# Talking-heads attention with layer norm and soft mixture-of-experts, four batches

A Trainium2 kernel in raw Bass, and a series of changes to it. Each change is traced through the code, then its result is given.

For each batch the kernel walks 256 query tiles: PE computes scores into `psS`, DVE takes row maxima, ACT exponentiates into `pr`, and ACT, DVE and Pool split the result into fp16 parts `ph` and `pl`. Two tiles later PE's `turn` mixes the heads into `psP`, ACT and DVE copy that into `PT`, and after every eight tiles PE's `output` accumulates four pieces into `psO`. The row tail (output projection, layer norm, router logits and softmax) runs through `psM`, spread over numbered slots of the next iteration. Each engine runs its own program, on PE, ACT, DVE and Pool unrolled within a batch, and ordered by counting semaphores whose wait values are computed from the tile index `T`, the group `Gd` or the row `R`. Many counts start at one, which is the extra `+ 1` in their waits.

## The inputs

The reference program's inputs, by name, type and shape:

~~~text
L0_attn_x: float32 [4, 2048, 256]
L0_attn_Wqkv: float32 [768, 256]
L0_attn_bqkv: float32 [768]
L0_attn_Wpre: float32 [16, 16]
L0_attn_Wpost: float32 [16, 16]
L0_attn_Wout: float32 [256, 256]
L0_attn_bout: float32 [256]
L0_ffn_ln_gamma: float32 [256]
L0_ffn_ln_beta: float32 [256]
L0_ffn_mu: float32 [256, 16, 16]
L0_ffn_scale: float32 [1]
L0_ffn_w1: float32 [16, 256, 64]
L0_ffn_b1: float32 [16, 64]
L0_ffn_w2: float32 [16, 64, 256]
L0_ffn_b2: float32 [16, 256]
~~~

## The kernel

This version passes the check below. Parts that the changes do not touch are left out, as marked.

~~~python
from contextlib import ExitStack
import math
import concourse.bass as bass
from concourse import mybir
import numpy as np
F32 = mybir.dt.float32
F32R = mybir.dt.float32r
F16 = mybir.dt.float16
I32 = mybir.dt.int32
ALU = mybir.AluOpType
ACT = mybir.ActivationFunctionType
X = mybir.AxisListType.X
P = 128
B, N, DIM = 4, 2048, 256
H, HD = 16, 16
HALF = HD // 2
KT = DIM // P
QI = P // H
HQ = QI // 2
HP = P // 2
TI = 16
NIT = N // (TI * QI)
TG = 8
GI = TG * QI
JT = N // P
NC = 4
CW = N // NC
JC = JT // NC
JH = JT // 2
LC = 3
NL = LC * CW
N2 = N // 2
GQ = H // 4
E, S, HID = 16, 16, 64
ES = E * S
EP = E // 2
PSCALE = 1024.0
LIFT = 14
RLIFT = 24
MDROP = PSCALE * 2.0 ** -RLIFT
ASCALE, KSCALE = 256.0, 16.0
SSCALE = 1.0 / (ASCALE * KSCALE)
LN_EPS = 1e-5
NORM_EPS2 = 1e-24
MAGIC = 1597463007.0
LOW = -3.0e38
NEWTON = 3
PE_SLOT = dict(y=3, turn_u=11, logits=12, turn_c=15)
ACT_SLOT = dict(turn_u=11, weigh=13, turn_c=15)
DVE_SLOT = dict(residual=4, stats=4, seed1=5, centre=6, norm1=8, norm2=8, squares=8, seed2=9,
                keep=12, weigh=13, combine=14)
POOL_SLOT = dict(bias=1, root1=6, root2=10)
def seq_layer(nc, x, xT, wqk, wv, bqk, bv, wpre, wpost, imask, wout, bout, gamma, beta, mu, scale,
              w1, b1, w2, b2, cos_t, sin_t, ident_d, out):
    ctx = ExitStack()
    with ctx:
        def sb(name, shape, dt=F32):
            return ctx.enter_context(nc.sbuf_tensor(name, shape, dt))
        def sem(name):
            return ctx.enter_context(nc.semaphore(name))
        d_x1 = nc.dram_tensor("d_x1", (B, NIT, P, DIM), F32).ap()
        d_xn = nc.dram_tensor("d_xn", (B, NIT, P, DIM), F32).ap()
        d_lg = nc.dram_tensor("d_lg", (B, NIT, P, ES), F32).ap()
        d_ct = nc.dram_tensor("d_ct", (B, NIT, P, KT, P), F32).ap()
        big = sb("big", [P, JT * H * GI])
        PT = big[:, :].bitcast(F16).rearrange("p (j g s i) -> p j g s i", j=JT, g=H, s=2)
        KH = sb("KH", [P, KT, N], F16)
        KL = sb("KL", [P, KT, N], F16)
        V = sb("V", [P, JT, H, 2, HD], F16)
        Q = sb("Q", [P, KT, N])
        AH = sb("AH", [P, TG, KT, P], F16)
        AL = sb("AL", [P, TG, KT, P], F16)
# ... lines 73 to 128 left out
        def part(n):
            nonlocal o
            v = big[:, o:o + n]
            o += n
            return v
# ... lines 134 to 143 left out
        XN = part(JT * (DIM + 1)).rearrange("p (r d) -> p r d", r=JT)
        LG = part(JT * ES).rearrange("p (r e) -> p r e", r=JT)
        CT = part(JT * ES).rearrange("p (r e) -> p r e", r=JT)
        MB = part(ES)
# ... lines 148 to 150 left out
        SO = part(KT * DIM).rearrange("p (k d) -> p k d", k=KT)
        HB = part(EP * S).rearrange("p (a s) -> p a s", a=EP)
# ... lines 153 to 159 left out
        psS = ctx.enter_context(nc.psum_tensor("psS", [P, NC, CW], F32))
        psP = ctx.enter_context(nc.psum_tensor("psP", [P, 2, CW], F32))
        psO = ctx.enter_context(nc.psum_tensor("psO", [P, CW], F32))
        psM = ctx.enter_context(nc.psum_tensor("psM", [P, CW], F32))
# ... lines 164 to 224 left out
        FROM_ONE = [s_A, s_nb, s_f, s_tot, s_rec, s_r0, s_rp, s_rh, s_rl, s_pl, s_plg, s_D, s_F, s_y, s_mx, s_exp, s_ph,
# ... lines 226 to 229 left out
        CONSTS = [(wpre_s[:, :], wpre), (wpost_s[0:HP, :], wpost_2), (wpost_s[HP:P, :], wpost_2),
# ... lines 231 to 234 left out
        def apart(e):
            e.sem_inc(s_carry, 1)
        def barrier(e, k):
            e.drain().then_inc(s_gone, 1)
            e.wait_ge(s_gone, 5 * k)
            apart(e)
        MEET = 3
        LEAD = TG - 1
        NW = 8 * NEWTON + 1
        MP_MAXT, MP_MB, MP_SLOTS = 1, 2, 3
        MP_SIT, MP_H, MP_SO = 4, 5, 6
        MP = 6 + JT
        MD_CM, MD_DG = 1, 2
        MD_MB = 3
        MD_SUB = 4
        MD_REC, MD_SI, MD_SIT, MD_HB, MD_HZ, MD_SO = 9, 10, 11, 12, 13, 14
        MD_ROW = MD_SO
        MD_OUT = MD_ROW + 2 * JT + 1 + 3 + 4 * NEWTON
        MD = MD_OUT + 4
        MA = 6
        @block.sync
        def _(sp):
            for dst, src in CONSTS:
                sp.dma_start(dst, src).then_inc(s_const, 16)
            def tables():
                sp.dma_start(wqk_s, wqk).then_inc(s_w, 16)
                sp.dma_start(wv_s, wv).then_inc(s_w, 16)
                sp.dma_start(cos_s, cos_t).then_inc(s_w, 16)
                sp.dma_start(sin_s, sin_t).then_inc(s_w, 16)
            tables()
            barrier(sp, 1)
            with sp.Fori(0, B) as b:
# ... lines 267 to 271 left out
                def row_load(r):
                    R = b * NIT + r
                    sp.wait_ge(s_xb, R + 1)
                    sp.dma_start(xr[:, :], x[b][r]).then_inc(s_xr, 16)
                def row_stores(r):
                    R = b * NIT + r
# ... lines 278 to 285 left out
                def moe_rows(r0, r1):
                    sp.dma_start(LG[:, r0:r1, :], d_lg[b][r0:r1].rearrange("r p e -> p r e")).then_inc(s_ld, 16)
                    sp.dma_start(XN[:, r0:r1, 0:DIM], d_xn[b][r0:r1].rearrange("r p d -> p r d")).then_inc(s_ld, 16)
                    sp.dma_start(CT[:, r0:r1, :], d_ct[b][r0:r1].rearrange("r p k n -> p r (k n)"))\
                      .then_inc(s_ldc, 16)
                    sp.dma_start(X1[:, r0:r1, :], d_x1[b][r0:r1].rearrange("r p d -> p r d")).then_inc(s_ldc, 16)
# ... lines 292 to 294 left out
                row_load(NIT - 1)
                tiles = (b + 1) * (NIT * TI)
                sp.wait_ge(s_F, (b + 1) * (2 * NIT * NC) + NC)
                sp.wait_ge(s_A, tiles * 4 + 1)
# ... lines 299 to 319 left out
        def _(g):
# ... lines 321 to 325 left out
            with g.Fori(0, B) as b:
# ... lines 327 to 344 left out
                def mixq(it, t, fresh):
                    T = (b * NIT + it) * TI + t
                    if not fresh:
                        g.wait_ge(s_S, T * NC - (TG - 1) * NC)
                    g.wait_ge(s_A, T * 4 + 1)
                    for h in range(2):
                        i0 = it * (TI * QI) + (t * QI + h * HQ)
                        v = at[:, :, h * HP:(h + 1) * HP].rearrange("p k (g i) -> p k g i", g=H)
                        apart(g)
                        g.tensor_tensor(v, Q[:, :, bass.ds(i0, HQ)].unsqueeze(2).broadcast_to([P, KT, H, HQ]),
                                        wpre_q[:, :].unsqueeze(1).unsqueeze(3).broadcast_to([P, KT, H, HQ]),
                                        ALU.mult).then_inc(s_A, 1)
                def mixq_high(it, t):
                    T = (b * NIT + it) * TI + t
                    g.wait_ge(s_A, T * 4 + 2 + 1)
                    apart(g)
                    g.tensor_copy(AH[:, t % TG, :, :], at[:, :, :]).then_inc(s_A, 1)
                def mixq_low(it, t):
                    T = (b * NIT + it) * TI + t
                    g.wait_ge(s_A, T * 4 + 3 + 1)
                    g.tensor_tensor(AL[:, t % TG, :, :], at[:, :, :], AH[:, t % TG, :, :],
                                    ALU.subtract).then_inc(s_A, 1)
                def add_bias(r):
                    R = b * NIT + r
                    g.wait_ge(s_xr, R * 16 + 16)
                    g.wait_ge(s_t1, R + 1)
                    g.tensor_tensor(xb[:, :], xr[:, :], bout_s[:, :], ALU.add).then_inc(s_xb, 1)
                def newton(r, n0, n1, v, y, z, last):
                    R = b * NIT + r
                    for n in range(n0, n1):
                        g.wait_ge(s_nw, R * NW + n + 1)
                        m = (n - 4 * NEWTON) % 4 if n >= 4 * NEWTON else n % 4
                        if n == last:
                            g.tensor_tensor(z, y, scale_s[:, :], ALU.mult).then_inc(s_nw, 1)
# ... lines 379 to 382 left out
                        elif m == 2:
                            apart(g)
                            g.tensor_scalar(z, z, -0.5, 1.5, ALU.mult, ALU.add).then_inc(s_nw, 1)
                        else:
                            g.tensor_tensor(y, y, z, ALU.mult).then_inc(s_nw, 1)
                def root1(r, n0, n1):
                    if n0 == 0:
                        g.wait_ge(s_seed, b * NIT + r + 1)
                    newton(r, n0, n1, vr[:, :], yr[:, :], zr[:, :], -1)
                def root2(r, n0, n1):
                    if n0 == 0:
                        g.wait_ge(s_sq, b * NIT + r + 1)
                    newton(r, 4 * NEWTON + n0, 4 * NEWTON + n1, vq[:, :], yq[:, :], zq[:, :], NW - 1)
                def roots(t, r, place):
                    if r is None:
                        return
                    k = t - POOL_SLOT["root1"]
                    if 0 <= k < 2:
                        a0, a1 = ((0, 2), (2, 3), (3, 5), (5, 6))[place]
                        root1(r, 6 * k + a0, 6 * k + a1)
                    k = t - POOL_SLOT["root2"]
                    if 0 <= k < 2:
                        a0, a1 = ((0, 2), (2, 3), (3, 5), (5, 6))[place]
                        root2(r, 6 * k + a0, 6 * k + a1)
                        if k == 1 and place == 3:
                            root2(r, 12, 13)
                def low(T, t, early):
                    g.wait_ge(s_ph, T * 2 + 2 + 1)
                    if not early:
                        g.wait_ge(s_D, (T - 1) * 2 + 1)
                    g.tensor_tensor(pl[:, t % 2, NL:N], pr[:, t % 2, NL:N], ph[:, t % 2, NL:N],
                                    ALU.subtract).then_inc(s_plg, 1)
                def total(T, t):
                    p = t % 2
                    g.wait_ge(s_exp, T * 2 + 2 + 1)
                    g.wait_ge(s_f, T + 1 + 1)
                    apart(g)
                    g.tensor_scalar(tot[:, p:p + 1], sums[:, p, 0:1], f0[:, p:p + 1], sums[:, p, 1:2],
                                    ALU.mult, ALU.add).then_inc(s_tot, 1)
                def first_half(T, t):
                    p = t % 2
                    g.wait_ge(s_rec, T + 1 + 1)
                    g.tensor_tensor(rr[:, p, 0:1], rr[:, p, 1:2], f0[:, p:p + 1], ALU.mult).then_inc(s_r0, 1)
                def post(T, t):
                    g.wait_ge(s_r0, T + 1 + 1)
                    g.wait_ge(s_rl, T + 1)
                    apart(g)
                    g.tensor_tensor(rp[:, :, :], rt[:, :].unsqueeze(1).broadcast_to([P, 2, HP]),
                                    rr[:, t % 2, :].unsqueeze(2).broadcast_to([P, 2, HP]), ALU.mult).then_inc(s_rp, 1)
                def post_high(T, t, early):
                    g.wait_ge(s_rp, T + 1 + 1)
                    if not early:
                        g.wait_ge(s_D, (T - 3) * 2 + 1)
                    apart(g)
                    g.tensor_copy(rh[:, t % 4, :, :], rp[:, :, :]).then_inc(s_rh, 1)
                def post_low(T, t):
                    g.wait_ge(s_rh, T + 1 + 1)
                    g.tensor_tensor(rl[:, t % 4, :, :], rp[:, :, :], rh[:, t % 4, :, :],
                                    ALU.subtract).then_inc(s_rl, 1)
                def slot(it, t, first, work, live=True):
                    T = (b * NIT + it) * TI + t
                    one = not (first and t < 1)
                    t_1 = (t - 1) % TI
                    if one:
                        total(T - 1, t_1)
                    if live:
                        mixq(it, t + LEAD, first and t + LEAD < TG)
                    roots(t, work, 0)
                    if one:
                        first_half(T - 1, t_1)
                        post(T - 1, t_1)
                    if live:
                        mixq_high(it, t + LEAD)
                    if one:
                        post_high(T - 1, t_1, first and t < 5)
                    if live:
                        mixq_low(it, t + LEAD)
                    if one:
                        post_low(T - 1, t_1)
                    roots(t, work, 1)
                    if one:
                        low(T - 1, t_1, first and t < 3)
                    roots(t, work, 2)
                    if work is not None and t == POOL_SLOT["bias"]:
                        add_bias(work)
                    roots(t, work, 3)
                for t in range(LEAD):
                    mixq(0, t, True)
                    mixq_high(0, t)
                    mixq_low(0, t)
                for t in range(TI):
                    slot(0, t, True, None)
                for it in range(1, NIT - 1):
                    for t in range(TI):
                        slot(it, t, False, it - 1)
                for t in range(TI):
                    slot(NIT - 1, t, False, NIT - 2, t + LEAD < TI)
                slot(NIT, 0, False, None, False)
                add_bias(NIT - 1)
                root1(NIT - 1, 0, 4 * NEWTON)
                root2(NIT - 1, 0, 4 * NEWTON + 1)
                barrier(g, b * MEET + 3)
                barrier(g, b * MEET + 4)
        @block.scalar
        def _(a):
            barrier(a, 1)
            with a.Fori(0, B) as b:
                for c in range(NC):
                    for f in range(4):
# ... lines 492 to 495 left out
                        a.activation(raw[c % 2][:, f, :], psS[:, f, :], ACT.Identity,
                                     bias=bqk_s[:, f:f + 1]).then_inc(s_raw, 1)
                    for k, kr in enumerate((kr0, kr1)):
                        a.wait_ge(s_rk, b * (8 * NC) + 8 * c + 3 + 3 * k)
# ... lines 500 to 502 left out
                def bound(T, t, h):
                    p = t % 2
                    m = 2 * h
                    a.wait_ge(s_mx, T * 3 + 2 * h + 1 + 1)
                    a.activation(nb[:, p, h:h + 1], top[:, p, m:m + 1], ACT.Copy, bias=LIFT * math.log(2.0),
                                 scale=-SSCALE).then_inc(s_nb, 1)
                def exps(T, t, h, early):
                    p = t % 2
                    a.wait_ge(s_nb, T * 2 + h + 1 + 1)
                    if not early:
                        a.wait_ge(s_pl, (T - 2) * 2 + h + 1 + 1)
                        if h == 0:
                            a.wait_ge(s_tot, T - 2 + 1 + 1)
                        else:
                            a.wait_ge(s_plg, T - 2 + 1 + 1)
                    a.activation(pr[:, p, h * N2:(h + 1) * N2], psS[:, 2 * h:2 * h + 2, :].rearrange("p c n -> p (c n)"),
                                 ACT.Exp, bias=nb[:, p, h:h + 1], scale=SSCALE,
                                 accum_out=sums[:, p, h:h + 1]).then_inc(s_exp, 1)
                def factor(T, t, early):
                    p = t % 2
                    if not early:
                        a.wait_ge(s_r0, T - 2 + 1 + 1)
                    a.activation(f0[:, p:p + 1], nb[:, p, 0:1], ACT.Exp, bias=nb[:, p, 1:2], scale=-1.0).then_inc(s_f, 1)
                def mixed_high(T, t, c, Gd):
                    hf, ih = c // 2, c % 2
                    a.wait_ge(s_D, T * 2 + hf + 1 + 1)
                    if t % TG == 0:
                        a.wait_ge(s_F, Gd * NC + 2 * hf + 2)
                    i0 = (t % TG) * QI + ih * HQ
                    a.activation(PT[:, hf * JH:(hf + 1) * JH, :, 0, i0:i0 + HQ],
                                 psP[:, ih, :].rearrange("p (j g i) -> p j g i", j=JH, g=H),
                                 ACT.Copy, scale=MDROP).then_inc(s_mh, 1)
                def highs(T, t, h, early):
                    cs = slice(h * N2, (h + 1) * N2)
                    a.wait_ge(s_exp, T * 2 + h + 1 + 1)
                    if not early:
                        a.wait_ge(s_D, (T - 2) * 2 + h + 1 + 1)
                    a.activation(ph[:, t % 2, cs], pr[:, t % 2, cs], ACT.Copy).then_inc(s_ph, 1)
                def turn(r):
                    R = b * NIT + r
                    a.wait_ge(s_xuT, R + 1)
                    a.activation(xuT[:, :, :], psM[:, 0:DIM].rearrange("p (k n) -> p k n", k=KT),
                                 ACT.Copy).then_inc(s_xuTc, 1)
                def weigh(r):
                    R = b * NIT + r
                    a.wait_ge(s_nrm, R + 1)
                    a.activation(ew[:, :], lg[:, :], ACT.Exp, bias=nrm[:, 0:1], scale=1.0,
                                 accum_out=es_[:, 0:1]).then_inc(s_E, 1)
                def store_c(r):
                    R = b * NIT + r
                    a.wait_ge(s_CT, R + 1)
                    a.activation(cT[:, :, :], psM[:, 0:ES].rearrange("p (k n) -> p k n", k=KT),
                                 ACT.Copy).then_inc(s_CTc, 1)
                def slot(it, t, first, work, live=True):
                    T = (b * NIT + it) * TI + t
                    G = (b * NIT + it) * 2
                    early = first and t < 2
                    def mixed(c):
                        if not (first and t < 2):
                            mixed_high(T - 2, (t - 2) % TI, c, G + (t - 2) // TG)
                    mixed(0)
                    mixed(1)
                    if live:
                        bound(T, t, 0)
                        exps(T, t, 0, early)
                        highs(T, t, 0, early)
                    mixed(2)
                    mixed(3)
                    if live:
                        bound(T, t, 1)
                        exps(T, t, 1, early)
                        factor(T, t, early)
                        highs(T, t, 1, early)
                    if work is not None and t == ACT_SLOT["turn_u"]:
                        turn(work)
                    if work is not None and t == ACT_SLOT["weigh"]:
                        weigh(work)
                    if work is not None and t == ACT_SLOT["turn_c"]:
                        store_c(work)
                for t in range(TI):
                    slot(0, t, True, None)
                for it in range(1, NIT):
                    for t in range(TI):
                        slot(it, t, False, it - 1)
                slot(NIT, 0, False, None, False)
                slot(NIT, 1, False, None, False)
                turn(NIT - 1)
                weigh(NIT - 1)
                store_c(NIT - 1)
                barrier(a, b * MEET + 3)
                for q in range(4):
                    a.wait_ge(s_md, b * MD + MD_SUB + q + 1)
                    v = LG[:, 4 * q:4 * q + 4, :]
                    a.activation(v, v, ACT.Exp).then_inc(s_ma, 1)
                a.wait_ge(s_md, b * MD + MD_HZ)
                for e2 in range(2):
                    rows = slice(e2 * HID, (e2 + 1) * HID)
                    a.activation(HDg[rows, :, e2 * S:(e2 + 1) * S], HB[rows, :, :], ACT.Gelu)\
                        .then_inc(s_ma, 1)
                barrier(a, b * MEET + 4)
        @block.vector
        def _(v):
# ... lines 605 to 622 left out
            def link(ins):
                nonlocal n
                ins.then_inc(s_setup, 1)
                n += 1
                v.wait_ge(s_setup, n)
# ... lines 628 to 637 left out
            with v.Fori(0, B) as b:
# ... lines 639 to 676 left out
                def half_max(T, t, h):
                    v.wait_ge(s_S, T * NC + 2 * h + 2)
                    v.tensor_reduce(top[:, t % 2, h:h + 1], psS[:, 2 * h:2 * h + 2, :].rearrange("p c n -> p (c n)"),
                                    X, ALU.max).then_inc(s_mx, 1)
                def row_bound(T, t):
                    v.wait_ge(s_mx, T * 3 + 2 + 1)
                    v.tensor_tensor(top[:, t % 2, 2:3], top[:, t % 2, 0:1], top[:, t % 2, 1:2], ALU.max).then_inc(s_mx, 1)
                def mixed_low(T, t, c):
                    v.wait_ge(s_mh, T * NC + c + 1 + 1)
                    hf, ih = c // 2, c % 2
                    i0 = (t % TG) * QI + ih * HQ
                    js = slice(hf * JH, (hf + 1) * JH)
                    v.scalar_tensor_tensor(out=PT[:, js, :, 1, i0:i0 + HQ],
                                           in0=psP[:, ih, :].rearrange("p (j g i) -> p j g i", j=JH, g=H),
                                           scalar=MDROP, in1=PT[:, js, :, 0, i0:i0 + HQ],
                                           op0=ALU.mult, op1=ALU.subtract).then_inc(s_ml, 1)
                def out_copy(Gd, half, R):
                    v.wait_ge(s_F, (Gd + 1) * NC + NC)
                    v.wait_ge(s_y, R + 1)
                    v.tensor_reduce(ot[:, :, half * GI:(half + 1) * GI],
                                    psO[:, :].rearrange("p (q s i) -> p q i s", q=GQ, s=2), X,
                                    ALU.add).then_inc(s_oc, 1)
                def recip(T, t):
                    p = t % 2
                    v.wait_ge(s_tot, T + 1 + 1)
                    v.reciprocal(rr[:, p, 1:2], tot[:, p:p + 1]).then_inc(s_rec, 1)
                def low(T, t, h, early):
                    cs = (slice(0, N2), slice(N2, NL))[h]
                    v.wait_ge(s_ph, T * 2 + h + 1 + 1)
                    if not early:
                        v.wait_ge(s_D, (T - 2) * 2 + h + 1 + 1)
                    v.tensor_tensor(pl[:, t % 2, cs], pr[:, t % 2, cs], ph[:, t % 2, cs], ALU.subtract)\
                        .then_inc(s_pl, 1)
                STEPS = ("stats", "aggr", "var1", "var2", "half1", "centre", "norm2", "squares", "var3", "half2",
                         "column", "recip")
                DV = len(STEPS)
                def done(ins):
                    ins.then_inc(s_dv, 1)
                def after(R, step):
                    v.wait_ge(s_dv, R * DV + STEPS.index(step) + 1 + b + 1)
                def residual(r):
                    R = b * NIT + r
                    v.wait_ge(s_y, R + 1 + 1)
                    v.wait_ge(s_xb, R + 1 + 1)
                    v.tensor_tensor(t1[:, :], psM[:, 0:DIM], xb[:, :], ALU.add).then_inc(s_t1, 1)
                def stats(r):
                    R = b * NIT + r
                    v.wait_ge(s_t1, R + 1 + 1)
                    done(v.bn_stats(st[:, :], t1[:, :]))
                def aggr(r):
                    R = b * NIT + r
                    after(R, "stats")
                    apart(v)
                    done(v.bn_aggr(mv[:, :], st[:, :]))
                def variances(r):
                    R = b * NIT + r
                    after(R, "aggr")
                    done(v.tensor_scalar(vr[:, 0:1], mv[:, 1:2], LN_EPS, None, ALU.add))
                    done(v.tensor_scalar(vr[:, 1:2], mv[:, 1:2], 1.0 + LN_EPS, LN_EPS * LN_EPS,
                                         ALU.mult, ALU.add))
                def halve1(r):
                    R = b * NIT + r
                    after(R, "var2")
                    done(v.tensor_scalar(ir[:, :], vr[:, :].bitcast(I32), 1, None, ALU.logical_shift_right))
                def seed1(r):
                    R = b * NIT + r
                    after(R, "half1")
                    v.tensor_scalar(yr[:, :].bitcast(I32), ir[:, :], -1.0, MAGIC, ALU.mult, ALU.add).then_inc(s_seed, 1)
                def centre(r):
                    done(v.scalar_tensor_tensor(out=t2[:, :], in0=t1[:, :], scalar=mv[:, 0:1], in1=gamma_s[:, :],
                                                op0=ALU.subtract, op1=ALU.mult))
                def norm1(r):
                    R = b * NIT + r
                    v.wait_ge(s_nw, R * NW + 4 * NEWTON + 1)
                    v.wait_ge(s_st, R * 64 + 1)
                    v.tensor_scalar(x1[:, :], t1[:, :], mv[:, 0:1], yr[:, 0:1],
                                    ALU.subtract, ALU.mult).then_inc(s_x1, 1)
                def norm2(r):
                    R = b * NIT + r
# ... lines 756 to 759 left out
                def squares(r):
                    R = b * NIT + r
# ... lines 762 to 765 left out
                def bound(r):
                    R = b * NIT + r
                    after(R, "squares")
                    done(v.tensor_scalar(vq[:, :], tt[:, 0:1], NORM_EPS2, None, ALU.max))
                def halve2(r):
                    R = b * NIT + r
                    after(R, "var3")
                    done(v.tensor_scalar(iq[:, :], vq[:, :].bitcast(I32), 1, None, ALU.logical_shift_right))
                def seed2(r):
                    R = b * NIT + r
                    after(R, "half2")
                    v.tensor_scalar(yq[:, :].bitcast(I32), iq[:, :], -1.0, MAGIC, ALU.mult, ALU.add).then_inc(s_sq, 1)
                def keep(r):
                    R = b * NIT + r
                    v.wait_ge(s_L, R + 1)
                    v.wait_ge(s_nw, R * NW + NW + 1)
                    v.tensor_scalar(lg[:, :], psM[:, 0:ES], zq[:, 0:1], None, ALU.mult).then_inc(s_Lc, 1)
                def row_max(r):
                    R = b * NIT + r
                    v.wait_ge(s_Lc, R + 1)
                    v.tensor_reduce(nrm[:, 0:1], lg[:, :], X, ALU.max, negate=True).then_inc(s_nrm, 1)
                def column(r):
                    done(v.tensor_tensor(colmax[:, :], colmax[:, :], lg[:, :], ALU.max))
                def esum(r):
                    R = b * NIT + r
                    v.wait_ge(s_E, R + 1)
                    done(v.reciprocal(er[:, 0:1], es_[:, 0:1]))
                def combine(r):
                    R = b * NIT + r
                    after(R, "recip")
                    v.tensor_scalar(ew[:, :], ew[:, :], er[:, 0:1], None, ALU.mult).then_inc(s_C, 1)
                def rows(t, r, place):
                    if r is None:
                        return
                    D_ = DVE_SLOT
                    if place == 0:
                        if t == D_["seed1"]:
                            variances(r)
                    elif place == 1:
                        if t == D_["residual"]:
                            residual(r)
                        if t == D_["norm1"]:
                            norm1(r)
                        if t == D_["weigh"]:
                            row_max(r)
                        if t == D_["combine"]:
                            esum(r)
                        if t == D_["seed2"]:
                            bound(r)
                        if t == D_["centre"]:
                            centre(r)
                    elif place == 2:
                        if t == D_["stats"]:
                            stats(r)
                        if t == D_["seed1"]:
                            halve1(r)
                        if t == D_["norm2"]:
                            norm2(r)
                        if t == D_["weigh"]:
                            column(r)
                        if t == D_["combine"]:
                            combine(r)
                        if t == D_["seed2"]:
                            halve2(r)
                    elif place == 3:
                        if t == D_["keep"]:
                            keep(r)
                        if t == D_["seed1"]:
                            seed1(r)
                        if t == D_["squares"]:
                            squares(r)
                        if t == D_["seed2"]:
                            seed2(r)
                        if t == D_["stats"]:
                            aggr(r)
                def slot(it, t, first, work, live=True):
                    T = (b * NIT + it) * TI + t
                    two = not (first and t < 2)
                    one = not (first and t < 1) and (live or t < 1)
                    t_1, t_2 = (t - 1) % TI, (t - 2) % TI
                    if live:
                        half_max(T, t, 0)
                    if one:
                        recip(T - 1, t_1)
                    rows(t, work, 0)
                    if t % TG == 3 and not (first and t < TG):
                        out_copy((b * NIT + it) * 2 + t // TG - 1, (t // TG + 1) % 2, b * NIT + it - (1 if t < TG else 0))
                    if two:
                        mixed_low(T - 2, t_2, 0)
                        mixed_low(T - 2, t_2, 1)
                    rows(t, work, 1)
                    if one:
                        low(T - 1, t_1, 1, first and t < 3)
                    if live:
                        half_max(T, t, 1)
                        row_bound(T, t)
                    rows(t, work, 2)
                    if two:
                        mixed_low(T - 2, t_2, 2)
                        mixed_low(T - 2, t_2, 3)
                    if live:
                        low(T, t, 0, first and t < 2)
                    rows(t, work, 3)
                for t in range(TI):
                    slot(0, t, True, None)
                for it in range(1, NIT):
                    for t in range(TI):
                        slot(it, t, False, it - 1)
                slot(NIT, 0, False, None, False)
                slot(NIT, 1, False, None, False)
                out_copy((b + 1) * (NIT * 2) - 1, 1, b * NIT + NIT - 1)
                for step in (residual, stats, aggr, variances, halve1, seed1, centre, norm1, norm2, squares, bound,
                             halve2, seed2, keep, row_max, column, esum, combine):
                    step(NIT - 1)
                barrier(v, b * MEET + 3)
                m0 = b * MD
                v.wait_ge(s_mp, b * MP + MP_MAXT)
# ... lines 883 to 923 left out
                def step(ins):
                    nonlocal n
                    ins.then_inc(s_md, 1)
                    n += 1
                    v.wait_ge(s_md, m0 + n)
# ... lines 929 to 944 left out
        def _(pe):
# ... lines 946 to 950 left out
            with pe.Fori(0, B) as b:
# ... lines 952 to 971 left out
                barrier(pe, b * MEET + 2)
                def scores(T, t, c, fresh):
                    k8 = t % TG
                    if c == 0:
                        pe.wait_ge(s_A, T * 4 + 4 + 1)
                    if not fresh:
                        pe.wait_ge(s_exp, (T - 1) * 2 + c // 2 + 1 + 1)
                    n = 0
                    for A_, K_ in ((AH, KH), (AL, KH), (AH, KL)):
                        for k in range(KT):
                            mm = pe.matmul(psS[:, c, :], A_[:, k8, k, :], K_[:, k, c * CW:(c + 1) * CW],
                                           start=n == 0, stop=n == 5)
                            n += 1
                    mm.then_inc(s_S, 1)
                def turn(T, t, hf, fresh):
                    if hf == 0:
                        pe.wait_ge(s_rl, T + 1 + 1)
                        pe.wait_ge(s_pl, T * 2 + 1 + 1)
                    else:
                        pe.wait_ge(s_pl, T * 2 + 2 + 1)
                        pe.wait_ge(s_plg, T + 1 + 1)
                    if not fresh:
                        pe.wait_ge(s_ml, T * NC + 2 * hf + 1)
                    for j in range(JH):
                        cs = slice((hf * JH + j) * P, (hf * JH + j + 1) * P)
                        for n, (p_, r_) in enumerate(((ph, rh), (ph, rl), (pl, rh))):
                            for ih in range(2):
                                rows = slice(ih * HP, (ih + 1) * HP)
                                mm = pe.matmul(psP[:, ih, j * HP:(j + 1) * HP], p_[rows, t % 2, cs],
                                               r_[rows, t % 4, hf, :], start=n == 0, stop=n == 2,
                                               tile_position=(ih * HP, 0))
                    mm.then_inc(s_D, 1)
                def output(Tn, Gd, pieces):
                    if 0 in pieces:
                        pe.wait_ge(s_oc, Gd + 1)
                    for c in pieces:
                        pe.wait_ge(s_ml, Tn * NC - NC + c // 2 * 2 + 2 + 1)
                        for j in range(c * JC, (c + 1) * JC):
                            for q in range(GQ):
                                for w in range(4):
                                    g_ = 4 * q + w
                                    mm = pe.matmul(psO[32 * w:32 * w + 32, q * P:(q + 1) * P],
                                                   V[:, j, g_, :, :], PT[:, j, g_, :, :],
                                                   start=j == 0 and q == 0, stop=j == JT - 1,
                                                   skip_group_check=True, tile_position=(0, 32 * w))
                        mm.then_inc(s_F, 1)
                def y(r):
                    R = b * NIT + r
                    pe.wait_ge(s_oc, R * 2 + 2 + 1)
                    pe.wait_ge(s_CTc, R + 1)
                    for q in range(GQ):
                        mm = pe.matmul(psM[:, 0:DIM], ot[:, q, :], wout_s[:, q, :], start=q == 0, stop=q == GQ - 1)
                    mm.then_inc(s_y, 1)
                def turn_u(r):
                    R = b * NIT + r
                    pe.wait_ge(s_xn, R + 1)
                    for k in range(KT):
                        mm = pe.transpose(psM[:, k * P:(k + 1) * P], xn[:, k * P:(k + 1) * P], ident[:, :])
                    mm.then_inc(s_xuT, 1)
                def logits(r):
                    R = b * NIT + r
                    pe.wait_ge(s_xuTc, R + 1)
                    for k in range(KT):
                        mm = pe.matmul(psM[:, 0:ES], xuT[:, k, :], mu_s[:, k, :], start=k == 0, stop=k == KT - 1)
                    mm.then_inc(s_L, 1)
                def turn_c(r):
                    R = b * NIT + r
                    pe.wait_ge(s_C, R + 1)
                    for k in range(KT):
                        mm = pe.transpose(psM[:, k * P:(k + 1) * P], ew[:, k * P:(k + 1) * P], ident[:, :])
                    mm.then_inc(s_CT, 1)
                def slot(it, t, first, work, live=True):
                    T = (b * NIT + it) * TI + t
                    two = not (first and t < 2)
                    t_2 = (t - 2) % TI
                    fresh = first and t == 2
                    def pieces(*which):
                        if t % TG == 2 and not (first and t < TG):
                            output(T - 2, (b * NIT + it) * 2 + t // TG - 1, which)
                    if live:
                        scores(T, t, 0, first and t < 1)
                    pieces(0)
                    if live:
                        scores(T, t, 1, first and t < 1)
                    pieces(1)
                    if two:
                        turn(T - 2, t_2, 0, fresh)
                    if work is not None and t == PE_SLOT["turn_u"]:
                        turn_u(work)
                    if live:
                        scores(T, t, 2, first and t < 1)
                    pieces(2)
                    if live:
                        scores(T, t, 3, first and t < 1)
                    pieces(3)
                    if work is not None and t == PE_SLOT["logits"]:
                        logits(work)
                    if two:
                        turn(T - 2, t_2, 1, False)
                    if work is not None and t == PE_SLOT["y"]:
                        y(work)
                    if work is not None and t == PE_SLOT["turn_c"]:
                        turn_c(work)
                for t in range(TI):
                    slot(0, t, True, None)
                for it in range(1, NIT):
                    for t in range(TI):
                        slot(it, t, False, it - 1)
                slot(NIT, 0, False, None, False)
                slot(NIT, 1, False, None, False)
                Tl = (b * NIT + NIT) * TI
                output(Tl, (b + 1) * (NIT * 2) - 1, range(NC))
                for work in (y, turn_u, logits, turn_c):
                    work(NIT - 1)
                barrier(pe, b * MEET + 3)
                m0 = b * MP
                for k in range(KT):
                    mm = pe.transpose(psM[:, k * P:(k + 1) * P], colmax[:, k * P:(k + 1) * P], ident[:, :])
                mm.then_inc(s_mp, 1)
                pe.wait_ge(s_md, b * MD + MD_DG)
                for k in range(KT):
# ... lines 1093 to 1131 left out
def _tables():
# ... lines 1133 to 1135 left out
    for f in (np.cos, np.sin):
        t = f(freqs.astype(np.float64)).astype(np.float32).T
        both.append(np.ascontiguousarray(np.tile(t, (H, 1))))
    return both
def kernel(**inputs):
    import concourse.bacc as bacc
    from concourse.bass_utils import run_bass_kernel_spmd as run
    a = {k[3:]: np.asarray(v) for k, v in inputs.items()}
    wq = a["attn_Wqkv"]
    order = (np.arange(H)[:, None] * HD + np.arange(HALF)[None, :]).reshape(-1)
    rows = np.concatenate([order, order + HALF, DIM + order, DIM + order + HALF])
    def halves(m):
        return m.reshape(KT, P, -1).transpose(1, 0, 2)
    def wide(v):
        return np.broadcast_to(v.reshape(1, -1), (P, v.size))
    cos_t, sin_t = _tables()
    wo = np.tile(a["attn_Wout"].T.reshape(GQ, 4, 1, HD, DIM).transpose(1, 2, 3, 0, 4), (1, 2, 1, 1, 1))
    wo = wo.reshape(P, GQ, DIM)
    arrays = dict(
        x=a["attn_x"].reshape(B, NIT, P, DIM),
        xT=a["attn_x"].transpose(0, 2, 1).reshape(B, KT, P, N).transpose(0, 2, 1, 3),
        wqk=halves(wq[rows].T), wv=halves(wq[2 * DIM:].T),
        bqk=a["attn_bqkv"][rows].reshape(4, P).T, bv=wide(a["attn_bqkv"][2 * DIM:]),
        wpre=np.repeat(a["attn_Wpre"].T, HALF, axis=0), wpost=np.repeat(a["attn_Wpost"].T, QI, axis=0),
        imask=np.tile(np.eye(QI, dtype=np.float32), (H, 1)),
# ... lines 1161 to 1167 left out
    arrays = {k: np.ascontiguousarray(v) for k, v in arrays.items()}
    nc = bacc.Bacc("TRN2", target_bir_lowering=False, num_devices=1)
    args = {k: nc.dram_tensor("in_" + k, v.shape, F32, kind="ExternalInput").ap() for k, v in arrays.items()}
    out = nc.dram_tensor("out_0", (B, NIT, P, DIM), F32, kind="ExternalOutput").ap()
# ... lines 1172 to 1175 left out
~~~

## The check

Each version is built for the chip and then run in the instruction-level simulator with its race detector on. The run must end, and the outputs must be finite and agree with the reference within bounds. A version can fail by a data race (a PSUM bank conflict among them), a semaphore race, a deadlock, NaN or inf, wrong values, a read of memory that it has not written, or a refusal by the build. The simulator fills memory that was never written with NaN and refuses most reads of bytes that still belong to an earlier tile.

## Change 1, to the kernel above

~~~diff
--- before.py
+++ after.py
@@ -45,10 +45,10 @@
 MAGIC = 1597463007.0
 LOW = -3.0e38
 NEWTON = 3
-PE_SLOT = dict(y=3, turn_u=11, logits=12, turn_c=15)
-ACT_SLOT = dict(turn_u=11, weigh=13, turn_c=15)
+PE_SLOT = dict(y=3, turn_u=12, logits=13, turn_c=15)
+ACT_SLOT = dict(turn_u=12, weigh=14, turn_c=15)
 DVE_SLOT = dict(residual=4, stats=4, seed1=5, centre=6, norm1=8, norm2=8, squares=8, seed2=9,
-                keep=12, weigh=13, combine=14)
+                keep=13, weigh=14, combine=15)
 POOL_SLOT = dict(bias=1, root1=6, root2=10)
 def seq_layer(nc, x, xT, wqk, wv, bqk, bv, wpre, wpost, imask, wout, bout, gamma, beta, mu, scale,
               w1, b1, w2, b2, cos_t, sin_t, ident_d, out):
~~~

The change moves the row-tail steps of PE, ACT and DVE from turn_u through combine one slot later, and leaves both turn_c steps in slot 15. Two things are to be checked: whether turn_c can obtain s_C from a combine in the same slot without a cycle of waits, and whether psM passes from turn_u through logits and keep to turn_c with each reader finished before the next write.

DVE issues `esum` at place 1 and `combine` at place 2 of slot 15. `esum` waits `s_E` from `weigh` in ACT slot 14, which waits `s_nrm` from `row_max` in DVE slot 14. Ahead of `combine` in slot 15 also stand `recip(T - 1, t_1)`, whose `total` opens Pool slot 15; both `half_max` calls, which need scores 1 and 3 of tile T; `mixed_low` 0 and 1, which through `mixed_high` need `turn(T - 2, t_2, 0)`; and `low(T - 1, t_1, 1)`, which needs `highs` of ACT slot 14. PE issues those scores and that turn before `turn_c`, the last call of its slot, and none of them waits `s_C`. The waits close no circle.

`turn_u` writes `psM` in PE slot 12, and ACT's `turn` copies it in slot 12 and raises `s_xuTc`. `logits`, in slot 13, opens with `pe.wait_ge(s_xuTc, R + 1)`, so its write follows that read. `keep`, in DVE slot 13, waits `s_L`, reads `psM` and raises `s_Lc`. From there `row_max`, `weigh`, `esum`, `combine` and `turn_c` each wait for the one before, so `turn_c` writes after `keep` has read.

Verdict: it passes the check.

Result: the version passed the check.

## Change 2, to the kernel above

~~~diff
--- before.py
+++ after.py
@@ -562,6 +562,8 @@
                             mixed_high(T - 2, (t - 2) % TI, c, G + (t - 2) // TG)
                     mixed(0)
                     mixed(1)
+                    if not (first and t < 1) and (live or t < 1):
+                        highs(T - 1, (t - 1) % TI, 1, first and t < 3)
                     if live:
                         bound(T, t, 0)
                         exps(T, t, 0, early)
@@ -572,7 +574,6 @@
                         bound(T, t, 1)
                         exps(T, t, 1, early)
                         factor(T, t, early)
-                        highs(T, t, 1, early)
                     if work is not None and t == ACT_SLOT["turn_u"]:
                         turn(work)
                     if work is not None and t == ACT_SLOT["weigh"]:
@@ -843,6 +844,9 @@
                     two = not (first and t < 2)
                     one = not (first and t < 1) and (live or t < 1)
                     t_1, t_2 = (t - 1) % TI, (t - 2) % TI
+                    if two:
+                        mixed_low(T - 2, t_2, 0)
+                        mixed_low(T - 2, t_2, 1)
                     if live:
                         half_max(T, t, 0)
                     if one:
@@ -850,20 +854,16 @@
                     rows(t, work, 0)
                     if t % TG == 3 and not (first and t < TG):
                         out_copy((b * NIT + it) * 2 + t // TG - 1, (t // TG + 1) % 2, b * NIT + it - (1 if t < TG else 0))
-                    if two:
-                        mixed_low(T - 2, t_2, 0)
-                        mixed_low(T - 2, t_2, 1)
-                    rows(t, work, 1)
                     if one:
                         low(T - 1, t_1, 1, first and t < 3)
+                    rows(t, work, 1)
+                    if two:
+                        mixed_low(T - 2, t_2, 2)
+                        mixed_low(T - 2, t_2, 3)
+                    rows(t, work, 2)
                     if live:
                         half_max(T, t, 1)
                         row_bound(T, t)
-                    rows(t, work, 2)
-                    if two:
-                        mixed_low(T - 2, t_2, 2)
-                        mixed_low(T - 2, t_2, 3)
-                    if live:
                         low(T, t, 0, first and t < 2)
                     rows(t, work, 3)
                 for t in range(TI):
@@ -1045,29 +1045,29 @@
                     two = not (first and t < 2)
                     t_2 = (t - 2) % TI
                     fresh = first and t == 2
-                    def pieces(*which):
-                        if t % TG == 2 and not (first and t < TG):
-                            output(T - 2, (b * NIT + it) * 2 + t // TG - 1, which)
+                    def piece(c):
+                        if t % TG == (1 if c == 0 else 2) and not (first and t < TG):
+                            output(T - t % TG, (b * NIT + it) * 2 + t // TG - 1, (c,))
                     if live:
                         scores(T, t, 0, first and t < 1)
-                    pieces(0)
+                    piece(1)
+                    if two:
+                        turn(T - 2, t_2, 0, fresh)
                     if live:
                         scores(T, t, 1, first and t < 1)
-                    pieces(1)
-                    if two:
-                        turn(T - 2, t_2, 0, fresh)
+                    piece(2)
                     if work is not None and t == PE_SLOT["turn_u"]:
                         turn_u(work)
                     if live:
                         scores(T, t, 2, first and t < 1)
-                    pieces(2)
-                    if live:
-                        scores(T, t, 3, first and t < 1)
-                    pieces(3)
+                    piece(3)
                     if work is not None and t == PE_SLOT["logits"]:
                         logits(work)
                     if two:
                         turn(T - 2, t_2, 1, False)
+                    if live:
+                        scores(T, t, 3, first and t < 1)
+                    piece(0)
                     if work is not None and t == PE_SLOT["y"]:
                         y(work)
                     if work is not None and t == PE_SLOT["turn_c"]:
@@ -1080,7 +1080,7 @@
                 slot(NIT, 0, False, None, False)
                 slot(NIT, 1, False, None, False)
                 Tl = (b * NIT + NIT) * TI
-                output(Tl, (b + 1) * (NIT * 2) - 1, range(NC))
+                output(Tl, (b + 1) * (NIT * 2) - 1, range(1, NC))
                 for work in (y, turn_u, logits, turn_c):
                     work(NIT - 1)
                 barrier(pe, b * MEET + 3)
~~~

The change defers highs of the second half to the next slot, reorders the DVE and PE slots, and issues output piece 0 one slot earlier. Two things are to be checked: whether the waits on s_ph, s_D, s_ml and s_mx stay free of a cycle in the new orders, and whether piece(0) runs once per group, tail included, after the mixed_low writes it reads.

The deferred `highs(T - 1, (t - 1) % TI, 1, first and t < 3)` stands ahead of `highs(T, t, 0, early)`, so `s_ph` still rises half 0, half 1 for each tile. It waits for `exps` of slot T - 1 and turn 1 of T - 3. In slot T, `turn(T - 2, t_2, 0)` releases `mixed(0)` and `mixed(1)`, then `mixed_low` 0 and 1 at the top of DVE. Their `s_ml` releases `turn(T - 2, t_2, 1)`, whose `s_pl` and `s_plg` come from slot T - 1. That turn releases `mixed(2)`, `mixed(3)` and `mixed_low` 2 and 3. Scores 3 follows it on PE, then `half_max(T, t, 1)` and `row_bound`, whose `s_mx` releases `bound(T, t, 1)`. Every edge points forward.

`piece(0)` runs at `t % TG == 1`, the others at 2, and `T - t % TG` gives both one group start Tn. Group 0 comes at t 9 and 10. For the last group `slot(NIT, 1, ...)` issues `piece(0)` and `range(1, NC)` the other three. `piece(0)` reads j 0 to 3, inside half 0, and waits `s_ml` through `mixed_low(Tn - 1, ., 1)`, issued at the top of DVE slot Tn + 1.

Verdict: it passes the check.

Result: the version passed the check.

## Change 3, on top of change 2

~~~diff
--- before.py
+++ after.py
@@ -567,13 +567,14 @@
                     if live:
                         bound(T, t, 0)
                         exps(T, t, 0, early)
-                        highs(T, t, 0, early)
                     mixed(2)
                     mixed(3)
                     if live:
+                        highs(T, t, 0, early)
                         bound(T, t, 1)
                         exps(T, t, 1, early)
                         factor(T, t, early)
+                        highs(T, t, 1, early)
                     if work is not None and t == ACT_SLOT["turn_u"]:
                         turn(work)
                     if work is not None and t == ACT_SLOT["weigh"]:
~~~

The change moves highs(T, t, 0, early) behind mixed(3) and adds highs(T, t, 1, early) after factor, beside the call for tile T - 1 near the top of the slot. Two things are to be checked: whether s_ph advances per tile by the count that both low functions assume, and whether every write of the second half of ph is ordered against the reads by low and turn.

One ACT slot now calls `highs` for T - 1 half 1, T half 0 and T half 1, so each tile raises `s_ph` three times, while both `low` functions count two. From one, tile 0 gives 2 for half 0, 3 for half 1 and 4 for half 1 again. DVE's `low` of tile 1, half 0, waits 1 * 2 + 0 + 2 = 4, so the repeat releases it before that half is written. That fault stands late in DVE slot 1, behind `half_max(T, t, 1)` and `row_bound`.

The added `highs(T, t, 1, early)` is the last ACT instruction of slot 0. In slot 1 `mixed(0)` and `mixed(1)` emit nothing, so the deferred call follows directly. Both write `ph[:, 0, 1024:2048]`, both wait only for `s_exp` at 3 from `exps` of half 1, and both skip `s_D` as early. ACT does not wait for the first one's `s_ph`, which also releases `low(T - 1, t_1, 1)` to read. The two writes carry equal values, harmless by themselves on a chip; the miscount is not. The adjacent pair is met first: a data race on `ph`.

Verdict: it fails with a data race.

Result: the version failed with a data race.

~~~text
RaceCondition: Single-core race (core 0)
WRITE(ph) without proper synchronization with prior op WRITE(ph) which is Activation instruction #31, but this WRITE is only synchronized with Activation instructions through #29.
Prior Instruction I-15166 : ACT Activation wait:S[s_exp]>=R[Activation_tmp_15160] out=[dt.float16@ph_set+1024:[[4096, 128], [1, 1024]]] in=[dt.float32@pr_set+1024:[[4096, 128], [1, 1024]], 0, 1, 0] func=ActivationFunctionType.Copy  update:S[s_ph]++1
Current Instruction I-15168 : ACT Activation wait:S[s_exp]>=R[Activation_tmp_15160] out=[dt.float16@ph_set+1024:[[4096, 128], [1, 1024]]] in=[dt.float32@pr_set+1024:[[4096, 128], [1, 1024]], 0, 1, 0] func=ActivationFunctionType.Copy  update:S[s_ph]++1
~~~

## Change 4, on top of change 2

~~~diff
--- before.py
+++ after.py
@@ -567,10 +567,10 @@
                     if live:
                         bound(T, t, 0)
                         exps(T, t, 0, early)
-                        highs(T, t, 0, early)
                     mixed(2)
                     mixed(3)
                     if live:
+                        highs(T, t, 0, early)
                         bound(T, t, 1)
                         exps(T, t, 1, early)
                         factor(T, t, early)
@@ -1080,7 +1080,7 @@
                 slot(NIT, 0, False, None, False)
                 slot(NIT, 1, False, None, False)
                 Tl = (b * NIT + NIT) * TI
-                output(Tl, (b + 1) * (NIT * 2) - 1, range(1, NC))
+                output(Tl, (b + 1) * (NIT * 2) - 1, range(NC))
                 for work in (y, turn_u, logits, turn_c):
                     work(NIT - 1)
                 barrier(pe, b * MEET + 3)
~~~

The change moves highs(T, t, 0, early) behind mixed(3) and makes the PE tail call output with range(NC) instead of range(1, NC). Two things are to be checked: whether s_F advances by exactly NC for the last group, so that out_copy and later batches wait correctly, and whether mixed(2) and mixed(3) can finish without needing the highs that now follows them.

The waits on `s_F` count from NC: `mixed_high` for Gd 0, half 1, asks 4 before any piece exists. In the first batch groups 0 to 30 bring it to 4 + 31 * 4 = 128. `slot(NIT, 1, False, None, False)` already issues `piece(0)`: 129. The tail's `range(NC)` issues piece 0 again, then 1, 2 and 3: 130 to 133. The last `out_copy` waits `(Gd + 1) * NC + NC` = 132, which piece 2 reaches while the 64 matmuls of piece 3, j 12 to 15, still write `psO`. Its `s_y` wait asks only for earlier rows. DVE therefore reads all 128 partitions of the `psO` bank while PE writes its strips, unordered; the Trainium skill's PSUM page makes that a collision with corrupted reads. The repeated piece restarts its sum at `start=j == 0 and q == 0`, so only its increment does harm, and the surplus also runs into later batches, behind barriers.

`mixed(2)` and `mixed(3)` wait for `turn(T - 2, t_2, 1)`, which needs `s_pl` and `s_plg` of T - 2 and `mixed_low` 0 and 1. None needs `s_ph` of tile T, so the moved `highs` blocks nothing. The race stands at `psO`.

Verdict: it fails with a data race.

Result: the version failed with a data race.

~~~text
PsumBankConflict: PSUM bank conflict (core 0): DVE READ(psO) and the earlier PE WRITE(psO) both use PSUM bank 6, partitions 0-31, and nothing orders them: the earlier instruction is PE instruction #39165 and engine DVE is only synchronized with PE instructions through #39128. Two engines may not access one 2048-byte PSUM bank within the same 32-partition quadrant at the same time, reads included and whether or not their bytes overlap (here partitions 0-31 on PE and 0-127 on DVE): the bank is one single-ported RAM per partition and the hardware does not arbitrate. On trn2 the NEFF runs to completion and NRT reports TRAINIUM_NC_ERROR_TYPE_PSUM_COLLISION (NRT_EXEC_COMPLETED_WITH_ERR, code 1004), a colliding read can return corrupted data and a colliding Activation or DVE write is mostly dropped; measured for every pairing of a PE write, an Activation read or write and a DVE read or write in one block, clean across quadrants and across banks. Order the two with a semaphore wait, or put them on different banks. (neuron-cc's scheduler fences such pairs, in a pass concourse does not run; Tile serializes the accesses to each PSUM bank.)
[cut]
~~~

## Change 5, on top of change 1

~~~diff
--- before.py
+++ after.py
@@ -20,6 +20,7 @@
 HP = P // 2
 TI = 16
 NIT = N // (TI * QI)
+ROWS = 5
 TG = 8
 GI = TG * QI
 JT = N // P
@@ -845,8 +846,6 @@
                     t_1, t_2 = (t - 1) % TI, (t - 2) % TI
                     if live:
                         half_max(T, t, 0)
-                    if one:
-                        recip(T - 1, t_1)
                     rows(t, work, 0)
                     if t % TG == 3 and not (first and t < TG):
                         out_copy((b * NIT + it) * 2 + t // TG - 1, (t // TG + 1) % 2, b * NIT + it - (1 if t < TG else 0))
@@ -856,6 +855,7 @@
                     rows(t, work, 1)
                     if one:
                         low(T - 1, t_1, 1, first and t < 3)
+                        recip(T - 1, t_1)
                     if live:
                         half_max(T, t, 1)
                         row_bound(T, t)
@@ -868,9 +868,10 @@
                     rows(t, work, 3)
                 for t in range(TI):
                     slot(0, t, True, None)
-                for it in range(1, NIT):
-                    for t in range(TI):
-                        slot(it, t, False, it - 1)
+                with v.Fori(0, (NIT - 1) // ROWS) as turns:
+                    for k in range(ROWS):
+                        for t in range(TI):
+                            slot(turns * ROWS + (k + 1), t, False, turns * ROWS + k)
                 slot(NIT, 0, False, None, False)
                 slot(NIT, 1, False, None, False)
                 out_copy((b + 1) * (NIT * 2) - 1, 1, b * NIT + NIT - 1)
@@ -1063,20 +1064,21 @@
                     pieces(2)
                     if live:
                         scores(T, t, 3, first and t < 1)
-                    pieces(3)
                     if work is not None and t == PE_SLOT["logits"]:
                         logits(work)
                     if two:
                         turn(T - 2, t_2, 1, False)
+                    pieces(3)
                     if work is not None and t == PE_SLOT["y"]:
                         y(work)
                     if work is not None and t == PE_SLOT["turn_c"]:
                         turn_c(work)
                 for t in range(TI):
                     slot(0, t, True, None)
-                for it in range(1, NIT):
-                    for t in range(TI):
-                        slot(it, t, False, it - 1)
+                with pe.Fori(0, (NIT - 1) // ROWS) as turns:
+                    for k in range(ROWS):
+                        for t in range(TI):
+                            slot(turns * ROWS + (k + 1), t, False, turns * ROWS + k)
                 slot(NIT, 0, False, None, False)
                 slot(NIT, 1, False, None, False)
                 Tl = (b * NIT + NIT) * TI
~~~

The change rolls the DVE and PE loops over it into Fori loops of ROWS steps, moves recip behind low, and moves pieces(3) behind the second turn. Two things are to be checked: whether the moved recip and pieces(3) leave the waits on s_rec, s_rl, s_D and s_F without a cycle, and whether the loops give slot every it from 1 to NIT - 1 with its row.

Ahead of `recip(T - 1, t_1)` in DVE slot T stand `half_max(T, t, 0)`, `mixed_low` 0 and 1 of T - 2, and `low(T - 1, t_1, 1)`. They need scores 1, `turn(T - 2, t_2, 0)` and `highs` of ACT slot T - 1. That turn waits `s_rl` of T - 2, from Pool slot T - 1, and `recip` waits `s_tot` from `total`, first in Pool slot T. Pool's `first_half` waits `s_rec`, and the `s_rl` it leads to for T - 1 is asked by PE only in slot T + 1. At `t % TG == 2`, `pieces(3)` follows `turn(T - 2, t_2, 1)` and waits `s_ml` of T - 3, from DVE slot T - 1. `mixed(2)` waits for that turn and for `s_F` of pieces 2 and 3, while of its own tile's copies the turn waits only for `mixed_low` 0 and 1, and its `s_pl` and `s_plg` come from slot T - 1. No circle forms.

`(NIT - 1) // ROWS` is 15 // 5 = 3. With k from 0 to 4, `turns * ROWS + (k + 1)` runs 1 to 15 and `turns * ROWS + k` gives rows 0 to 14, each `it` with `it - 1`. On DVE and PE `it` enters only wait values; addresses use `t`.

Verdict: it passes the check.

Result: the version passed the check.

## Change 6, on top of change 5

~~~diff
--- before.py
+++ after.py
@@ -450,30 +450,35 @@
                         mixq(it, t + LEAD, first and t + LEAD < TG)
                     roots(t, work, 0)
                     if one:
-                        first_half(T - 1, t_1)
-                        post(T - 1, t_1)
+                        low(T - 1, t_1, first and t < 3)
                     if live:
                         mixq_high(it, t + LEAD)
+                    roots(t, work, 1)
+                    if one:
+                        first_half(T - 1, t_1)
+                    if live:
+                        mixq_low(it, t + LEAD)
+                    roots(t, work, 2)
+                    if one:
+                        post(T - 1, t_1)
+                    if work is not None and t == POOL_SLOT["bias"]:
+                        add_bias(work)
                     if one:
                         post_high(T - 1, t_1, first and t < 5)
-                    if live:
-                        mixq_low(it, t + LEAD)
+                    roots(t, work, 3)
                     if one:
                         post_low(T - 1, t_1)
-                    roots(t, work, 1)
-                    if one:
-                        low(T - 1, t_1, first and t < 3)
-                    roots(t, work, 2)
-                    if work is not None and t == POOL_SLOT["bias"]:
-                        add_bias(work)
-                    roots(t, work, 3)
                 for t in range(LEAD):
                     mixq(0, t, True)
                     mixq_high(0, t)
                     mixq_low(0, t)
                 for t in range(TI):
                     slot(0, t, True, None)
-                for it in range(1, NIT - 1):
+                with g.Fori(0, (NIT - 1) // ROWS - 1) as turns:
+                    for k in range(ROWS):
+                        for t in range(TI):
+                            slot(turns * ROWS + (k + 1), t, False, turns * ROWS + k)
+                for it in range(NIT - ROWS, NIT - 1):
                     for t in range(TI):
                         slot(it, t, False, it - 1)
                 for t in range(TI):
@@ -582,9 +587,10 @@
                         store_c(work)
                 for t in range(TI):
                     slot(0, t, True, None)
-                for it in range(1, NIT):
-                    for t in range(TI):
-                        slot(it, t, False, it - 1)
+                with a.Fori(0, (NIT - 1) // ROWS) as turns:
+                    for k in range(ROWS):
+                        for t in range(TI):
+                            slot(turns * ROWS + (k + 1), t, False, turns * ROWS + k)
                 slot(NIT, 0, False, None, False)
                 slot(NIT, 1, False, None, False)
                 turn(NIT - 1)
~~~

The change reorders the Pool slot, with low ahead of first_half and the post steps spread between the roots, and rolls the Pool and ACT loops into Fori loops. Two things are to be checked: whether low's waits on s_ph and s_D are met without needing later Pool work of that slot, and whether the rolled and remaining loops visit each it once with its row.

In Pool slot T, `low(T - 1, t_1, first and t < 3)` waits `s_ph` for `highs` of T - 1, half 1, in ACT slot T - 1, and `s_D` for every turn through T - 3, the last in PE slot T - 1. That `highs` follows `exps`, which needs `s_pl` and `s_plg` of T - 3, and `factor`, which needs `s_r0` of T - 3; turn T - 3 needs `s_rl` and `s_plg` of T - 3. Pool raised all its own share of these in slot T - 2. The `s_D` wait also covers the last read of the `pl` buffer being overwritten. `first_half`, `post`, `post_high` and `post_low` keep their order, and `s_rl` of T - 1 is first asked by `turn` in PE slot T + 1. Nothing that `low` waits for needs later work of Pool slot T.

On Pool, `(NIT - 1) // ROWS - 1` is 2 turns, `it` 1 to 10 with rows 0 to 9; `range(NIT - ROWS, NIT - 1)` adds 11 to 14 with rows 10 to 13; the last loop adds 15 with row 14. ACT's 3 turns give 1 to 15 with rows 0 to 14. `i0` carries `it` into `bass.ds(i0, HQ)`.

Verdict: it passes the check.

Result: the version passed the check.
